# A change to a kernel

A Trainium2 kernel in raw Bass. Each change is traced through the code before it is run; then its result is given, and at the end why.

## The inputs

From the reference program:

~~~python
kernel_name = 'mk_audio_tower_d2_tok_audfeat1024_r4_3ebbc2'
~~~

The reference program's inputs, by name, type and shape:

~~~text
x: float32 [64, 375, 256]
L0_tok_conv_w: float32 [256, 256, 2]
L0_tok_conv_b: float32 [256]
L0_tok_ln_gamma: float32 [256]
L0_tok_ln_beta: float32 [256]
L0_attn_qkv_proj: float32 [768, 256]
L0_attn_qkv_bias: float32 [768]
L0_attn_out_proj: float32 [256, 256]
L0_attn_out_bias: float32 [256]
L0_ffn_w_gate: float32 [704, 256]
L0_ffn_w_up: float32 [704, 256]
L0_ffn_w_down: float32 [256, 704]
L1_attn_omega: float32 [64, 64]
L1_attn_wq: float32 [1024, 256]
L1_attn_wk: float32 [1024, 256]
L1_attn_wv: float32 [1024, 256]
L1_attn_wo: float32 [256, 1024]
L1_attn_bo: float32 [256]
L1_ffn_ln_gamma: float32 [256]
L1_ffn_ln_beta: float32 [256]
L1_ffn_fc1_q: int32 [256, 1024]
L1_ffn_fc1_scales: float32 [2, 1024]
L1_ffn_fc1_bias: float32 [1024]
L1_ffn_fc2_q: int32 [1024, 256]
L1_ffn_fc2_scales: float32 [8, 256]
L1_ffn_fc2_bias: float32 [256]
~~~

## The kernel

This version passes the check below. Parts that the changes do not touch are left out, as marked.

~~~python
import numpy as np
from contextlib import ExitStack
import concourse.bass as bass
from concourse import mybir
fp32 = mybir.dt.float32
fp32r = mybir.dt.float32r
int32 = mybir.dt.int32
ALU = mybir.AluOpType
ACT = mybir.ActivationFunctionType
AX = mybir.AxisListType
BATCH, SEQ, DM = 64, 375, 256
TOK = (SEQ + 1) // 2
EPS = 1e-5
KC = DM // 128
# ... lines 15 to 47 left out
def wait_for(eng, sem, count, last, per=1):
# ... lines 49 to 53 left out
class Steps:
    def __init__(self, eng, sem, tile, per):
        self.eng, self.sem, self.base, self.n, self.per = eng, sem, tile * per, 0, per
    def add(self, instruction):
        instruction.then_inc(self.sem, 1)
        self.n += 1
    def wait(self):
        self.eng.wait_ge(self.sem, self.base + self.n)
# ... lines 62 to 69 left out
def fp4_amax(dve, st, x, small, rows, width):
    st.add(dve.tensor_reduce(small[:rows, 0, :width // BLOCK], blocks(x), AX.X, ALU.max, apply_absolute_value=True))
def fp4_inverse(dve, st, small, rows, width, gain=1.0):
    amax, scale, inv = (small[:rows, k, :width // BLOCK] for k in range(3))
    st.wait()
    st.add(dve.tensor_scalar(scale, amax, 1.0 / (6.0 * gain), 1e-12, ALU.mult, ALU.max))
    st.wait()
    st.add(dve.tensor_scalar(inv, scale, gain * NUDGE, None, ALU.mult))
    st.wait()
    st.add(dve.reciprocal(inv, inv))
# ... lines 80 to 86 left out
def fp4_round2(dve, st, v, m, out):
    st.add(dve.scalar_tensor_tensor(v, m, MAGIC, v, ALU.max, ALU.subtract))
    st.wait()
    st.add(dve.scalar_tensor_tensor(out, m, MAGIC, v, ALU.max, ALU.subtract))
# ... lines 91 to 94 left out
        ident = ctx.enter_context(nc.sbuf_tensor("ident", [128, 128], fp32))
        eps = ctx.enter_context(nc.sbuf_tensor("eps", [128, 4], fp32))
        exponent = ctx.enter_context(nc.sbuf_tensor("exponent", [128, 4], fp32))
        w1_memory = ctx.enter_context(ExitStack())
        w1 = {n: w1_memory.enter_context(nc.sbuf_tensor(n, s, fp32, side="right")) for n, s in (
            ("wq_sb", [128, KC, INNER]), ("wk_sb", [128, KC, INNER]), ("wv_sb", [128, KC, INNER]),
            ("wo_sb", [128, CH, DM]))}
        w1_loaded = ctx.enter_context(nc.semaphore("w1_loaded"))
        layer0(nc, x, conv_w, conv_b, tok_g, tok_b, qkv_w, q_b, k_b, v_b, out_w, out_b, gate_w, up_w, down_w,
               h2_dram, ident, eps, exponent, w1, w1_loaded, wq, wk, wv, wo)
        layer1(nc, omega, bo, ln_g, ln_b, fc1_q, fc1_s, fc1_b, fc2_q, fc2_s, fc2_b, h2_dram, out, ident,
               eps, exponent, w1, w1_memory, w1_loaded)
def row_bc(ap, rows):
    return ap.rearrange("(a n) -> a n", a=1).broadcast_to([rows, ap.shape[0]])
def layer0(nc, x, conv_w, conv_b, tok_g, tok_b, qkv_w, q_b, k_b, v_b, out_w, out_b, gate_w, up_w, down_w,
           h2_dram, ident, eps, exponent, w1, w1_loaded, wq, wk, wv, wo):
    with ExitStack() as ctx:
        def sb(name, shape, dt=fp32):
            return ctx.enter_context(nc.sbuf_tensor(name, shape, dt))
        def sem(name):
            return ctx.enter_context(nc.semaphore(name))
        conv_sb = sb("conv_sb", [128, 2 * KC, DM])
        q_sb, k_sb, v_sb = (sb(n, [128, KC, DM]) for n in ("q_sb", "k_sb", "v_sb"))
        outw_sb = sb("outw_sb", [128, KC, DM])
        gate_w0, up_w0 = (tuple(sb(f"{n}_{p}", [128, KC, F0], fp32r) for p in ("hi", "lo")) for n in ("gate", "up"))
        down_w0 = tuple(sb(f"down_{p}", [128, len(F0C), DM], fp32r) for p in ("hi", "lo"))
# ... lines 121 to 127 stand in the diff
        y0 = sb("y0", [128, DM])
        h0 = sb("h0", [128, DM])
        h0b = [sb(f"h0b{i}", [128, DM]) for i in range(2)]
# ... lines 131 to 137 stand in the diff
        PT = sb("PT_sb", [128, PAIRS, 128])
        rden = sb("rden", [128, H0])
        att = sb("att", [128, H0, D0])
        attT = sb("attT", [128, KC, 128])
        h1 = [sb(f"h1_{i}", [128, DM]) for i in range(2)]
        h1b = [sb(f"h1b{i}", [128, DM]) for i in range(2)]
        ln2 = sb("ln2", [128, DM])
        xq = sb("xq", [128, DM])
        xqT = sb("xqT_hi", [128, KC, 128], fp32r), sb("xqT_lo", [128, KC, 128], fp32r)
        tanh_g = sb("tanh_g", [128, GW])
        hh = sb("hh", [128, F0])
        hq = sb("hq", [128, F0])
        hqT = tuple(sb(f"hqT_{p}", [128, len(F0C), 128], fp32r) for p in ("hi", "lo"))
        h2 = [sb(f"h2_{i}", [128, DM]) for i in range(2)]
        binade = sb("binade", [128, F0])
        small = sb("small", [128, 3, 128])
        binade_x, small_x = sb("binade_x", [128, DM]), sb("small_x", [128, 3, DM // BLOCK])
        stats, moments, rstd = sb("stats", [128, 3, 6]), sb("moments", [128, 3, 2]), sb("rstd", [128, 3, 1])
        nbias = sb("nbias", [128, 3, 1])
        psum = [ctx.enter_context(nc.psum_tensor(f"bank{i}", [128, 512], fp32)) for i in range(2)]
        tp, cv = psum
        sc = ctx.enter_context(nc.psum_tensor("sc", [128, 2, 512], fp32))
        pt = ctx.enter_context(nc.psum_tensor("pt", [128, 2, 512], fp32))
        gu = ctx.enter_context(nc.psum_tensor("gu", [128, 2, 512], fp32))
        wconv, wsmall, wqkv, wout = sem("wconv"), sem("wsmall"), sem("wqkv"), sem("wout")
        wconst, vones, wfold, vbias = sem("wconst"), sem("vones"), sem("wfold"), sem("vbias")
        wconv_hi, wconv_lo = sem("wconv_hi"), sem("wconv_lo")
        wpad, wtrans, whigh, wlow, wdown = sem("wpad"), sem("wtrans"), sem("whigh"), sem("wlow"), sem("wdown")
        W = {n: {k: sem(f"{n}_{k}") for k in ("loaded", "scales", "scaled", "abs", "round", "ready")}
             for n in ("gate", "up", "down")}
        wraw = {"gate": sb("graw", [128, GROUPS, DM]), "up": sb("uraw", [128, GROUPS, DM]), "down": sb("draw", [128, KC, F0])}
        wflat = {n: t[:].rearrange("p j k -> p (j k)") for n, t in wraw.items()}
        width = {"gate": GROUPS * DM, "up": GROUPS * DM, "down": KC * F0}
        wsmall_t = {n: sb(f"{n}_small", [128, 3, width[n] // BLOCK]) for n in wraw}
        wmag = {n: sb(f"{n}_mag", [128, width[n]]) for n in wraw}
        LAST = F0 - 128 * (GROUPS - 1)
# ... lines 174 to 184 stand in the diff
            return not isinstance(t, int) or 0 <= t - lag < TILES
        def wait(eng, name, count, per=1):
            wait_for(eng, S[name], count, TILES, per)
        def wait_step(eng, name, tile, per, k):
            if isinstance(tile, int) and not 0 <= tile < TILES:
                wait(eng, name, tile + 1, per)
            else:
                eng.wait_ge(S[name], tile * per + k)
        def bank_free(eng, t, prior, others):
            for name, tile, per, k in prior + (others if isinstance(t, int) else []):
                wait_step(eng, name, tile, per, k)
        def wait_stored(eng, name, t, par):
            if not isinstance(t, int) or t >= 0:
                eng.wait_ge(S[f"{name}{par}"], t * 16 + (32 - 16 * par))
        def slots(eng, slot, weights):
            first = 6
            last = first + (TILES - first) // 2 * 2 - 4
            for t in range(first):
                weights(t)
                slot(t, t % 2)
            with nc.Fori(first, last, 2, engines=(eng.engine,), hint_back_edge=True) as t:
                slot(t, 0)
                slot(t + 1, 1)
            for t in range(last, TILES + 4):
                slot(t, t % 2)
        with nc.Block() as block:
# ... lines 211 to 250 left out
                    wait_stored(sp, "h2_stored", TILES - 2 + (TILES + par) % 2, par)
            @block.tensor
            def _(pe):
                def transposes(dst, srcs, done):
                    for o, s in srcs:
                        w = s.shape[1]
                        last = pe.transpose(dst[0:w, o:o + 128], s, ident[:])
                    last.then_inc(S[done], 1)
                def v_product(t):
                    bank_free(pe, t, [("hh_step", t - 4, HH, HH)], [("vblk_ready", t - 2, 4, 4)])
                    wait(pe, "ln1T_copied", t)
                    for n in range(2):
                        for e in range(2):
                            for c in range(KC):
                                last = pe.matmul(gu[64 * e:64 * e + 64, 1, 128 * n:128 * (n + 1)],
                                                 ln1T[:, c, 64 * n:64 * n + 64], v_sb[:, c, 128 * e:128 * (e + 1)],
                                                 start=c == 0, stop=c == KC - 1)
                    last.then_inc(S["v_done"], 1)
                def conv(t, par):
                    bank_free(pe, t, [("h2_ready", t - 5, 1, 1)], [("h1_step", t - 3, H1S, 1), ("y_step", t - 1, YS, 1)])
                    wait(pe, "x_low", t + 1)
                    for c in range(2 * KC):
                        last = product3(pe, cv[:, 0:DM], [x[:, c, :] for x in xTs], [w[:, c, :] for w in conv_w0],
                                        c == 0, c == 2 * KC - 1)
                    last.then_inc(S["conv_done"], 1)
                def xq_transpose(t):
                    bank_free(pe, t, [("ln1T_copied", t - 1, 1, 1)],
# ... lines 278 to 296 stand in the diff
                                        [x[:, c, r * GW:(r + 1) * GW] for x in w], c == 0, c == KC - 1)
                    last.then_inc(S[done], 1)
                def gate(t, r):
                    if isinstance(t, int) and t == 3 and r == 0:
                        pe.wait_ge(wlow, 8)
                    if r == 0:
                        bank_free(pe, t, [("qk_copied", t - 1, QK, QK)], [("hh_step", t - 4, HH, 3)])
                        wait(pe, "xqT_split", t - 2)
                    else:
                        wait_step(pe, "hh_step", t - 3, HH, 1)
                    half_product(0, gate_w0, r, "gate_done")
                def up(t, r):
                    if r == 0:
                        bank_free(pe, t, [("vblk_ready", t - 1, 4, 4)], [("hh_step", t - 4, HH, HH)])
                    else:
                        wait_step(pe, "hh_step", t - 3, HH, 2)
                    half_product(1, up_w0, r, "up_done")
                def att_transpose(t):
                    bank_free(pe, t, [("xqT_split", t - 3, 1, 1)],
                              [("ln1T_copied", t - 1, 1, 1), ("attT_copied", t - 3, 1, 1)])
                    wait(pe, "att_step", t - 1, ATT)
                    av = att[:].rearrange("p h d -> p (h d)")
                    transposes(tp, [(128 * c, av[:, 128 * c:128 * (c + 1)]) for c in range(KC)], "att_transposed")
                def hq_transpose(t):
                    if isinstance(t, int) and t == 4:
                        pe.wait_ge(wlow, 8 + 6)
                    bank_free(pe, t, [("PT_copied", t - 2, 1, 1)], [("hqT_split", t - 5, 2, 2)])
# ... lines 324 to 327 left out
                def outproj(t):
                    bank_free(pe, t, [("y_step", t, YS, 1)], [("h2_ready", t - 5, 1, 1), ("h1_step", t - 3, H1S, 1)])
# ... lines 330 to 333 left out
                def down(t):
                    bank_free(pe, t, [("h1_step", t - 2, H1S, 1)], [("y_step", t, YS, 1), ("h2_ready", t - 5, 1, 1)])
# ... lines 336 to 345 left out
                def p_transpose(t):
                    if isinstance(t, int) and t == 2:
                        pe.wait_ge(wlow, 8)
                    bank_free(pe, t, [("hqT_split", t - 4, 2, 2)], [("PT_copied", t - 2, 1, 1)])
                    wait(pe, "probs_ready", t)
# ... lines 351 to 353 left out
                    last.then_inc(S["p_transposed"], 1)
                def qk_product(t):
                    if isinstance(t, int) and t == 0:
                        value_bias()
                        pe.wait_ge(wqkv, 16 * 3)
                    bank_free(pe, t, [("hh_step", t - 3, HH, 3)], [("qk_copied", t - 1, QK, QK)])
                    wait(pe, "ln1T_copied", t + 1)
                    for w, o in ((q_sb, 0), (k_sb, 256)):
                        for m in range(KC):
                            for c in range(KC):
                                last = pe.matmul(gu[:, 0, o + 128 * m:o + 128 * (m + 1)], w[:, c, 128 * m:128 * (m + 1)],
                                                 ln1T[:, c, :], start=c == 0, stop=c == KC - 1)
                    last.then_inc(S["qk_done"], 1)
                def pv_product(t, par):
                    wait(pe, "PT_copied", t)
                    wait(pe, "vblk_ready", t, 4)
                    for r in range(2):
                        for c in range(KC):
                            for m in range(2):
                                i = 4 * c + 2 * r + m
                                for n in range(2):
                                    last = pe.matmul(sc[64 * n:64 * n + 64, 0, VW * i:VW * (i + 1)],
                                                     PT[:, 4 * r + 2 * c + m, 64 * n:64 * n + 64], vblk[par][:, i, n, :],
                                                     start=True, stop=True)
                    last.then_inc(S["pv_done"], 1)
                def slot(t, par):
                    if exists(t, 0):
# ... lines 381 to 390 stand in the diff
                        down_jobs()
                    if exists(t, 3):
                        gate(t, 0)
                    if exists(t, 2):
                        att_transpose(t)
                    if exists(t, 4):
                        hq_transpose(t)
                    if exists(t, 3):
                        up(t, 0)
                    if exists(t, 2):
                        outproj(t)
                    if isinstance(t, int) and t == 2:
                        weight_jobs("up")
                    if exists(t, 3):
                        gate(t, 1)
                        up(t, 1)
                    if exists(t, 4):
                        down(t)
                    if exists(t, 0):
                        ln1_transpose(t)
                    if exists(t, 1):
                        p_transpose(t)
                    if exists(t, 0):
                        qk_product(t)
                    if exists(t, 1):
                        pv_product(t, 1 - par)
# ... lines 417 to 427 left out
                def value_bias():
                    pe.wait_ge(wfold, 4 + KC)
                    pe.wait_ge(wout, 32)
                    for c in range(KC):
                        last = pe.matmul(sc[:, 0, 0:DM], vb_wide[:, c, :], outw_sb[:, c, :], start=c == 0, stop=c == KC - 1)
                    last.then_inc(vbias, 1)
                def weight_jobs(n):
                    i = ("gate", "up").index(n)
                    pe.wait_ge(W[n]["ready"], 1)
                    pe.wait_ge(S["PT_copied"], 1)
                    for k in range(2 * KC):
                        if 4 * i + k >= 2:
                            pe.wait_ge(wlow, 4 * i + k - 1)
                        weight_rows(n, k // 2, k % 2)
                def down_jobs():
                    pe.wait_ge(W["down"]["ready"], 1)
                    pe.wait_ge(S["PT_copied"], 3)
                    for k in range(2 * KC):
                        c, h = k // 2, k % 2
                        if k >= 2:
                            pe.wait_ge(wlow, 8 + (2 * c - 1 if h == 0 else 3 * c))
                        for f, (b, w) in list(enumerate(F0C))[3 * h:3 * h + 3]:
                            last = pe.transpose(pt[0:w, h, 128 * (f - 3 * h):128 * (f - 3 * h + 1)],
                                                wraw["down"][:, c, b:b + w], ident[:])
                        last.then_inc(wtrans, 1)
                slots(pe, slot, weights)
            @block.scalar
            def _(act):
                def copy(dst, src, done):
                    act.activation(dst, src, ACT.Copy).then_inc(S[done], 1)
                def magnitude(dst, src, done):
                    act.activation(dst, src, ACT.Abs, scale=SLOPE).then_inc(S[done], 1)
                def q_copy(t):
                    for m in range(KC):
                        act.activation(qT[:, m, :], gu[:, 0, 128 * m:128 * (m + 1)], ACT.Identity,
                                       bias=qb_col[:, m:m + 1]).then_inc(S["qk_copied"], 1)
                def k_copy(t):
                    wait(act, "qk_done", t + 1)
# ... lines 466 to 472 stand in the diff
                    wait_step(act, "h1_step", t - 3, H1S, 1)
                    wait(act, "h2_ready", t - 4)
                    copy(h1b[par][:], h1[par][:], "h1b_ready")
                def v_copy(t, par):
                    wait(act, "v_done", t)
                    wait(act, "pv_done", t - 2)
                    for e in range(2):
                        p = slice(64 * e, 64 * e + 64)
                        for n in range(2):
                            c = e * (D0 + 1)
                            copy(vblk[par][p, :, n, c:c + D0],
                                 gu[p, 1, 128 * n:128 * (n + 1)].rearrange("p (i d) -> p i d", d=D0), "vblk_ready")
                def tanh(z, r):
                    wait_step(act, "gate_done", z, 2, r + 1)
                    if r == 0:
                        wait_step(act, "hh_step", z - 1, HH, 3)
                    else:
                        wait_step(act, "hh_step", z, HH, 1)
                    act.activation(tanh_g[:], gu[:, 0, 0:GW], ACT.Tanh, scale=0.5).then_inc(S["tanh_done"], 1)
                def att_copy(t):
                    wait(act, "att_transposed", t - 1)
                    wait(act, "outproj_done", t - 2)
                    copy(attT[:], tp[:, 0:256], "attT_copied")
                def exponentials(t):
                    wait(act, "shift_step", t, SHIFT)
                    act.activation(P[:], P[:], ACT.Exp, scale=SCALE0).then_inc(S["probs_ready"], 1)
# ... lines 499 to 510 left out
                def probs_copy(t):
                    wait(act, "p_transposed", t)
                    wait(act, "pv_done", t - 1)
                    copy(PT[:].rearrange("p i t -> p (i t)"), pt[:].rearrange("p a b -> p (a b)"), "PT_copied")
# ... lines 515 to 570 left out
                        weight_high("up")
                    if exists(t, 0):
                        ln1_normalize(t)
                    if exists(t, 2):
                        ln2_normalize(t, par)
                    if exists(t, 0):
                        ln1_copy(t)
                    if exists(t, 1):
                        probs_copy(t)
                    if exists(t, 3):
                        hq_magnitude(t)
                    if exists(t, 2):
                        xq_magnitude(t)
                    if exists(t, 0):
                        k_copy(t)
                        q_copy(t)
                    if isinstance(t, int) and t == 0:
                        weight_magnitude("up")
                    if isinstance(t, int) and t == 2:
                        weight_magnitude("down")
                def weight_magnitude(n):
                    act.wait_ge(W[n]["scaled"], 1)
                    act.activation(wmag[n][:], wflat[n], ACT.Abs, scale=SLOPE).then_inc(W[n]["abs"], 1)
                def weights(t):
                    if t == 0:
                        x_copy(0, 0)
# ... lines 597 to 603 stand in the diff
                    i = ("gate", "up").index(n)
                    for k in range(2 * KC):
                        c, h = k // 2, k % 2
                        act.wait_ge(wtrans, 4 * i + k + 1)
                        w = split(h)
                        copy_weight((gate_w0, up_w0)[i][0][:, c, w], pt[:, h, 0:w.stop - w.start])
                def down_copy():
                    for c in range(KC):
                        k = slice(128 * c, 128 * (c + 1))
                        for h in range(2):
                            act.wait_ge(wtrans, 8 + 2 * c + h + 1)
                            o = pt[:, h, 0:384].rearrange("p (f k) -> p f k", k=128)
                            n = 3 - h
                            act.activation(down_w0[0][:, 3 * h:3 * h + n, k], o[:, 0:n, :], ACT.Copy).then_inc(wdown, 1)
                        act.activation(down_w0[0][0:LAST, 5, k], o[0:LAST, 2, :], ACT.Copy).then_inc(wdown, 1)
                def copy_weight(dst, src):
                    act.activation(dst, src, ACT.Copy).then_inc(whigh, 1)
                slots(act, slot, weights)
            @block.vector
            def _(dve):
                def row_statistics(st, k, src):
                    st.wait()
                    st.add(dve.bn_stats(stats[:, k, :], src))
                def row_moments(st, k):
                    st.wait_alone(S["stats_seen"])
                    st.add(dve.bn_aggr(moments[:, k, :], stats[:, k, :]))
# ... lines 630 to 636 left out
                def conv_read(t):
                    wait(dve, "conv_done", t + 1)
                    wait(dve, "ln0", t)
                    st = Steps(dve, S["y_step"], t, YS)
                    st.add(dve.tensor_tensor(y0[:], cv[:, 0:DM], convb_bc[:], ALU.add))
                    return st
                def score_blocks():
                    return sc[:].rearrange("p c (h k) -> p (c h) k", k=64)
                def score_max(y):
                    wait(dve, "scores_done", y + 1)
                    st = Steps(dve, S["shift_step"], y, SHIFT)
                    st.add(dve.tensor_reduce(rowmax[:], score_blocks(), AX.X, ALU.max))
                    return st
                def score_shift(y, st):
                    wait(dve, "p_transposed", y)
                    st.wait()
                    st.add(dve.tensor_tensor(P[:], score_blocks(), rowmax[:].unsqueeze(2).broadcast_to([128, H0, 64]),
                                             ALU.subtract))
                    st.end()
                def glu_gate(z, r):
# ... lines 657 to 659 left out
                    dve.scalar_tensor_tensor(hh[:, r * GW:(r + 1) * GW], tanh_g[:], 1.0, gu[:, 0, 0:GW], ALU.add, ALU.mult)\
                        .then_inc(S["hh_step"], 1)
                def glu_up(z, r):
                    g = hh[:, r * GW:(r + 1) * GW]
                    wait_step(dve, "up_done", z, 2, r + 1)
                    dve.wait_ge(S["hh_step"], z * HH + (2 * r + 1))
                    dve.tensor_tensor(g, g, gu[:, 1, 0:GW], ALU.mult).then_inc(S["hh_step"], 1)
                def hq_scales(z):
                    wait(dve, "hq_ready", z)
                    wait(dve, "hh_step", z + 1, HH)
# ... lines 670 to 672 left out
                def h1_add(y, par):
# ... lines 674 to 676 left out
                    st = Steps(dve, S["h1_step"], y, H1S)
                    st.add(dve.tensor_tensor(h1[par][:], cv[:, 0:DM], h0b[par][:], ALU.add))
                    return st
                def h2_add(w, par):
# ... lines 681 to 683 left out
                    dve.tensor_tensor(h2[par][:], cv[:, 0:DM], h1b[par][:], ALU.add).then_inc(S["h2_ready"], 1)
# ... lines 685 to 692 left out
                def xq_scaled(st):
                    st.wait()
                    st.add(fp4_scaled(dve, ln2[:], ln2[:], small_x, 2, 128, DM))
# ... lines 696 to 700 left out
                def att_divide(y):
                    wait(dve, "pv_done", y + 1)
                    wait(dve, "att_transposed", y)
                    st = Steps(dve, S["att_step"], y, ATT)
                    o = sc[:, 0, 0:PAIRS * VW].rearrange("p (h d) -> p h d", d=D0 + 1)
                    st.add(dve.reciprocal(rden[:], o[:, :, D0]))
                    st.wait()
                    st.add(dve.tensor_tensor(att[:], o[:, :, 0:D0], rden[:].unsqueeze(2).broadcast_to([128, H0, D0]),
# ... lines 709 to 721 left out
                def ln0_statistics(t):
                    n_st = Steps(dve, S["st1"], t, ST1)
                    wait_step(dve, "gb_step", t, 3, 2)
                    n_st.add(dve.bn_stats(stats[:, 1, :], h0[:]))
                    return n_st
                def slot(t, par):
# ... lines 728 to 752 left out
                    if isinstance(t, int) and t == 0:
                        dve.wait_ge(wout, 32)
                        dve.wait_ge(vbias, 1)
                        dve.tensor_tensor(outb_bc[:], outb_bc[:], sc[:, 0, 0:DM], ALU.add).then_inc(wfold, 1)
# ... lines 757 to 790 left out
                    fp4_scales(dve, st, wflat[n], wsmall_t[n], 128, width[n])
                    st.end()
                def weight_round(n):
                    dve.wait_ge(W[n]["abs"], 1)
                    st = Steps(dve, W[n]["round"], 0, ROUND2_OPS)
                    fp4_round2(dve, st, wflat[n], wmag[n][:], wflat[n])
                    st.end()
                def weights(t):
                    if t == 0:
                        for n in ("gate", "up"):
                            dve.memset(wraw[n][LAST:128, GROUPS - 1, :], 0.0).then_inc(wpad, 1)
                        dve.wait_ge(wconst, 6)
                        for v in vblk:
                            for e in range(2):
                                for n in range(2):
                                    c = e * (D0 + 1) + D0
                                    dve.memset(v[64 * e:64 * e + 64, :, n, c:c + 1], 1.0).then_inc(vones, 1)
                        dve.wait_ge(wconst, 9)
                        dve.wait_ge(wconv, 16)
                        for kk in range(2):
                            for c in range(KC):
                                w = conv_sb[:, kk * KC + c, c * 128:(c + 1) * 128]
                                dve.scalar_tensor_tensor(w, ident[:], 0.5, w, ALU.mult, ALU.add).then_inc(wfold, 1)
                        dve.wait_ge(wfold, 4)
                        dve.wait_ge(wconv_hi, 1)
                        dve.tensor_tensor(conv_w0[1][:], conv_sb[:], conv_w0[0][:].bitcast(fp32), ALU.subtract)\
                            .then_inc(wconv_lo, 1)
# ... lines 818 to 825 stand in the diff
                        weight_scales("gate", 2)
                def weight_low(n):
                    i = ("gate", "up").index(n)
                    for k in range(2 * KC):
                        c, h = k // 2, k % 2
                        dve.wait_ge(whigh, 4 * i + k + 1)
                        w = split(h)
                        hi, lo = (x[:, c, w] for x in (gate_w0, up_w0)[i])
                        dve.tensor_tensor(lo, pt[:, h, 0:w.stop - w.start], hi.bitcast(fp32), ALU.subtract).then_inc(wlow, 1)
                def split(h):
                    return slice(384 * h, min(F0, 384 * (h + 1)))
                def down_low():
                    for c in range(KC):
                        k = slice(128 * c, 128 * (c + 1))
                        for h, p, g, count in ((0, 128, slice(0, 3), 1), (1, 128, slice(3, 5), 3), (1, LAST, slice(5, 6), 3)):
                            dve.wait_ge(wdown, 3 * c + count)
                            hi, lo = (x[0:p, g, k] for x in down_w0)
                            o = pt[0:p, h, 0:384].rearrange("p (f k) -> p f k", k=128)[:, g.start - 3 * h:g.stop - 3 * h, :]
                            dve.tensor_tensor(lo, o, hi.bitcast(fp32), ALU.subtract).then_inc(wlow, 1)
                slots(dve, slot, weights)
            @block.gpsimd
            def _(pool):
                def rsqrt(t, k):
                    name = f"rs{k}"
                    pool.tensor_tensor(rstd[:, k, :], moments[:, k, 1:2], eps[:, 0:1], ALU.add).then_inc(S[name], 1)
                    pool.tensor_scalar(nbias[:, k, :], moments[:, k, 0:1], -1.0, None, ALU.mult).then_inc(S[name], 1)
# ... lines 852 to 859 left out
                def slot(t, par):
# ... lines 861 to 863 left out
                    if exists(t, 1):
                        pool.wait_ge(S["gb_step"], 3 * (t - 1) + 2)
                        wait_step(pool, "h1_step", t - 3, H1S, 1)
                        pool.tensor_tensor(h0b[1 - par][:], h0[:], outb_bc[:], ALU.add).then_inc(S["gb_step"], 1)
                    if exists(t, 0):
                        wait(pool, "y_step", t + 1, YS)
# ... lines 870 to 873 left out
                        pool.tensor_tensor(h0[:], h0[:], tokb_bc[:], ALU.add).then_inc(S["gb_step"], 1)
                    if exists(t, -1):
                        x_low(t + 1, 1 - par)
                    if exists(t, 0):
                        wait(pool, "st1", t + 1, ST1)
# ... lines 879 to 885 left out
                    if exists(t, 2):
                        wait(pool, "h1_step", t - 1, H1S)
# ... lines 888 to 891 left out
                    if exists(t, 2):
                        wait(pool, "xq_step", t - 1, XQ)
                        fp4_scaled(pool, xq[:], xq[:], small_x, 1, 128, DM).then_inc(S["xq_ready"], 1)
                def weight_scaled(n):
                    pool.wait_ge(W[n]["scales"], SCALE_OPS)
                    fp4_scaled(pool, wflat[n], wflat[n], wsmall_t[n], 2, 128, width[n]).then_inc(W[n]["scaled"], 1)
                def weight_values(n):
                    pool.wait_ge(W[n]["round"], ROUND2_OPS)
                    fp4_scaled(pool, wflat[n], wflat[n], wsmall_t[n], 1, 128, width[n]).then_inc(W[n]["ready"], 1)
                def weights(t):
                    if t == 0:
                        pool.memset(ident[:], 0.0).then_inc(wconst, 1)
                        pool.memset(eighths[:], 1.0).then_inc(wconst, 1)
                        pool.memset(exponent[:], -0.5).then_inc(wconst, 1)
                        pool.memset(eps[:], EPS).then_inc(wconst, 1)
                        for v in vblk:
                            pool.memset(v[:], 0.0).then_inc(wconst, 1)
                        pool.wait_ge(wconst, 6)
                        pool.affine_select(out=ident[:], in_=ident[:], compare_op=ALU.not_equal, fill=1.0, base=0,
                                           pattern=[[-1, 128]], channel_multiplier=1).then_inc(wconst, 1)
                        pool.affine_select(out=eighths[:], in_=eighths[:], compare_op=ALU.is_ge, fill=0.0, base=0,
                                           pattern=[[-D0, 8]], channel_multiplier=1).then_inc(wconst, 1)
                        pool.wait_ge(wconst, 8)
                        pool.affine_select(out=eighths[:], in_=eighths[:], compare_op=ALU.is_ge, fill=0.0,
                                           base=D0 - 1, pattern=[[D0, 8]], channel_multiplier=-1).then_inc(wconst, 1)
                        x_low(0, 0)
# ... lines 918 to 924 stand in the diff
def product3(pe, out, lhs, rhs, start, stop):
    pe.matmul(out, lhs[0], rhs[1], start=start, stop=False)
    pe.matmul(out, lhs[1], rhs[0], start=False, stop=False)
    return pe.matmul(out, lhs[0], rhs[0], start=False, stop=stop)
def layer1(nc, omega, bo, ln_g, ln_b, fc1_q, fc1_s, fc1_b, fc2_q, fc2_s, fc2_b, h2_dram, out, ident, eps, exponent,
           w1, w1_memory, w1_loaded):
    GCH = SLOTS * CH
    with ExitStack() as ctx:
        def sb(name, shape, dt=fp32):
            return ctx.enter_context(nc.sbuf_tensor(name, shape, dt))
        def split(name, shape):
            return sb(name + "_hi", shape, fp32r), sb(name + "_lo", shape, fp32r)
        def sem(name):
            return ctx.enter_context(nc.semaphore(name))
        wq, wk, wv = (split(n, [128, KC, INNER]) for n in ("wq", "wk", "wv"))
        wo = split("wo", [128, CH, DM])
        fc1_w = sb("fc1_w", [128, KC, F1], fp32r)
        fc2 = split("fc2", [128, FC, DM])
        om, norm2 = split("omega2", [128, 128]), sb("norm2", [128, 128], fp32r)
        mask = sb("mask", [128, ST])
        bo_bc, lng_bc, lnb_bc, fc2b_bc = (sb(n, [128, DM]) for n in ("bo_bc", "lng_bc", "lnb_bc", "fc2b_bc"))
        fc1b, fc1s = sb("fc1b", [128, FC]), sb("fc1s", [128, KC * FC])
        A, B, SC = (ctx.enter_context(nc.psum_tensor(n, [128, 2, 512], fp32)) for n in ("bA", "bB", "bS"))
        O, TR = (ctx.enter_context(nc.psum_tensor(n, [128, 512], fp32)) for n in ("bO", "bT"))
        A_flat = A[:].rearrange("p i n -> p (i n)")
        V, hx, xn = sb("V", [128, QT, H1 * VH]), sb("hx", [128, QT, DM]), sb("xn", [128, QT, DM])
# ... lines 951 to 955 left out
        S = {n: sem(n) for n in (
            "stats_seen", "scores_seen", "h2_loaded", "stat3", "rs3", "xn_ready", "h3_start", "xn_transposed", "xT_hi", "xT_lo",
            "v_done", "v_copied_dve", "v_copied_act", "qk_done", "qk_hi", "qk_lo", "sq_hi", "sq_lo", "proj_done",
            "phi_ready", "s_done", "aT_ready", "av_done", "att1_step", "att1_transposed", "attT_hi", "attT_lo",
            "wo_done", "h3_added", "stat4", "rs4", "x4_ready", "res_step", "stat5", "rs5", "h5_ready", "h5_gb",
            "hT_transposed", "hT_hi", "hT_lo", "fc1_done", "pre_step0", "pre_step1", "tanh_done", "y_ready", "y_hi",
# ... lines 962 to 969 left out
        def rsqrt(pool, s, k, name):
            pool.tensor_tensor(rstd[:, k, :], moments[:, k, :, 1], eps[:, 0:QT], ALU.add).then_inc(S[name], 1)
            pool.wait_ge(S[name], 2 * s + 1)
            pool.tensor_tensor(rstd[:, k, :], rstd[:, k, :], exponent[:, 0:QT], ALU.pow).then_inc(S[name], 1)
        def statistics(dve, s, k, src, name):
            st = Steps(dve, S[name], s, 2 * QT)
            for q in range(QT):
                st.add(dve.bn_stats(stats[:, k, q, :], src[:, q, :]))
            st.wait_alone(S["stats_seen"])
            for q in range(QT):
                st.add(dve.bn_aggr(moments[:, k, q, :], stats[:, k, q, :]))
# ... lines 981 to 985 left out
        with ExitStack() as tmp:
            omega2 = tmp.enter_context(nc.sbuf_tensor("omega2", [128, 128], fp32))
            half = tmp.enter_context(nc.sbuf_tensor("half", [128, 128], fp32))
            with nc.Block() as block:
                @block.sync
                def _(sp):
# ... lines 992 to 997 left out
                    for h in range(2):
                        p = slice(64 * h, 64 * h + 64)
# ... lines 1000 to 1038 left out
                def _(dve):
# ... lines 1040 to 1047 left out
                    for h in range(2):
                        p = slice(64 * h, 64 * h + 64)
# ... lines 1050 to 1084 left out
        def wait(eng, name, slot_count, per=1):
            wait_for(eng, S[name], slot_count, SLOTS, per)
        def wait_g(eng, name, chunk_count, per=1):
# ... lines 1088 to 1120 left out
        with nc.Block() as block:
# ... lines 1122 to 1145 left out
            def _(pe):
# ... lines 1147 to 1170 left out
                def c3_scores(g, b):
# ... lines 1172 to 1175 left out
                    for i in range(2):
                        q = slice(QC * i, QC * (i + 1))
                        for o in range(0, HEAD, 64):
                            k = slice(HEADS[i] + o, HEADS[i] + o + 64)
                            for h in range(2):
                                p = slice(64 * h, 64 * h + 64)
                                pe.matmul(SC[o:o + 64, h, q], phi[b][p, 1, k], phi[b][p, 0, q], start=True, stop=True)
                    for i in range(2):
                        tail = slice(TAILS[i], TAILS[i] + TAIL)
                        for h in range(2):
                            p = slice(64 * h, 64 * h + 64)
# ... lines 1187 to 1189 left out
                def c4_av(g, b, sg, c):
# ... lines 1191 to 1194 left out
                    for h in range(2):
                        v = slice((2 * c + h) * VH, (2 * c + h + 1) * VH)
                        def dst(q):
                            return slice((2 * q + h) * VH, (2 * q + h + 1) * VH)
# ... lines 1199 to 1202 left out
                        for i in range(2):
                            p = slice(64 * i, 64 * i + 64)
                            pe.matmul(O[p, dst(2)], aT[b][:, h, TAILS[i]:TAILS[i] + TAIL], V[:, i, v],
                                      start=True, stop=False)
                        for i in range(2):
                            p = slice(64 * i, 64 * i + 64)
                            tails = slice(2 * QC + TAIL * i, 2 * QC + TAIL * (i + 1))
# ... lines 1210 to 1378 left out
            def _(dve):
# ... lines 1380 to 1390 left out
                def ec4(g):
# ... lines 1392 to 1394 left out
                    st.add(dve.tensor_scalar(den[:], o[:, :, :, D1], 1e-6, None, ALU.add))
                    st.wait()
                    st.add(dve.reciprocal(den[:], den[:]))
                    st.wait()
                    st.add(dve.tensor_tensor(att[:], o[:, :, :, 0:D1],
# ... lines 1400 to 1418 left out
                def add_rows(s, j, dst, ready, added):
                    if j > 0:
                        dve.wait_ge(S[added], s * 8 + 2 * j)
                    for i, q in enumerate((slice(0, 2), slice(2, 3))):
                        dve.wait_ge(S[ready], s * 8 + (2 * j + (i + 1)))
                        d = dst[:, q, :].rearrange("p q d -> p (q d)")
                        dve.tensor_tensor(d, A_flat[:, DM * q.start:DM * q.stop], d, ALU.add).then_inc(S[added], 1)
# ... lines 1426 to 1433 left out
                def fc1(s, f):
                    dve.wait_ge(S["fc1_done"], s * (2 * FC) + (2 * f + 2))
                    dve.wait_ge(S[f"pre_step{f % 2}"], s * 8 + (2 * (f // 2) + 1))
                    dve.scalar_tensor_tensor(pre[f % 2][:], A[:, 1, 0:NT], fc1s[:, FC + f:FC + f + 1], pre[f % 2][:],
                                             ALU.mult, ALU.add).then_inc(S[f"pre_step{f % 2}"], 1)
                def fc1_y(s, f):
                    dve.wait_ge(S["tanh_done"], s * FC + (f + 1))
                    y = tanh_y[f % 2][:]
                    dve.scalar_tensor_tensor(y, y, 1.0, pre[f % 2][:], ALU.add, ALU.mult).then_inc(S["y_ready"], 1)
                def fc_weights(k):
                    if k == 0:
                        dve.wait_ge(q1_loaded, 16)
                        dve.tensor_scalar(fc1_w[:], q1[:], -128.0, None, ALU.add).then_inc(fc_step, 1)
# ... lines 1447 to 1449 left out
                    if k == 2:
                        dve.wait_ge(q2_loaded, 16)
                        dve.wait_ge(fc_step, 2)
                        dve.scalar_tensor_tensor(w2[:], q2[:], -128.0, w2[:], ALU.add, ALU.mult).then_inc(fc_step, 1)
# ... lines 1454 to 1498 left out
            def _(pool):
# ... lines 1500 to 1505 left out
                def slot_work(s, c, par):
                    if c == 0 and has_slot(s - 2):
# ... lines 1508 to 1510 left out
                        pool.tensor_tensor(x4[:], x4[:], bc(lnb_bc), ALU.add).then_inc(S["h5_gb"], 1)
                    if c == 1 and has_slot(s):
# ... lines 1513 to 1515 left out
                        pool.tensor_tensor(h3[par][:], hx[:], bc(bo_bc), ALU.add).then_inc(S["h3_start"], 1)
                    if c == 2 and has_slot(s - 2):
                        r = res[par]
                        pool.wait_ge(S["res_step"], (s - 2) * 2 + 1)
                        pool.tensor_tensor(r[:], r[:], bc(fc2b_bc), ALU.add).then_inc(S["res_step"], 1)
# ... lines 1521 to 1528 left out
                    if c == 7 and has_slot(s - 1):
# ... lines 1530 to 1535 left out
                        pool.tensor_tensor(r[:], h3[1 - par][:], x4[:], ALU.add).then_inc(S["res_step"], 1)
# ... lines 1537 to 1586 left out
~~~

## The check

Each version is built for the chip and then run in the instruction-level simulator with its race detector on. The run must end, and the outputs must be finite and agree with the reference within bounds. A version can fail by a data race, a semaphore race, a deadlock, NaN or inf, wrong values, a read of memory that it has not written, or a refusal by the build. The simulator fills memory that was never written with NaN and refuses most reads of bytes that still belong to an earlier tile.

## Change 1, to the kernel above

~~~diff
--- before.py
+++ after.py
@@ -121,7 +121,7 @@
         convb_bc, tokg_bc, tokb_bc, outb_bc = (sb(n, [128, DM]) for n in ("convb_bc", "tokg_bc", "tokb_bc", "outb_bc"))
         qb_col, kb_col, vb_col = (sb(n, [128, KC]) for n in ("qb_col", "kb_col", "vb_col"))
         vb_wide = sb("vb_wide", [128, KC, 128])
-        eighths, rowmask, kb_masked = sb("eighths", [128, 8]), sb("rowmask", [128, 4]), sb("kb_masked", [128, KC, 4])
+        eighths, fourths, rowmask, kb_masked = sb("eighths", [128, 8]), sb("fourths", [128, 4]), sb("rowmask", [128, 2]), sb("kb_masked", [128, KC, 2])
         conv_w0 = tuple(sb(f"conv_{p}", [128, 2 * KC, DM], fp32r) for p in ("hi", "lo"))
         xT = [sb(f"xT{i}", [128, 2 * KC, 128]) for i in range(2)]
         xTs = sb("xT_hi", [128, 2 * KC, 128], fp32r), sb("xT_lo", [128, 2 * KC, 128], fp32r)
@@ -131,7 +131,7 @@
         ln1 = sb("ln1", [128, DM])
         ln1T = sb("ln1T", [128, KC, 128])
         qT = sb("qT", [128, KC, 128])
-        kblk = sb("kblk", [128, KC, 2, 4, 64])
+        kblk = sb("kblk", [128, KC, 2, 2, 64])
         vblk = [sb(f"vblk{i}", [128, PAIRS, 2, VW]) for i in range(2)]
         rowmax = sb("rowmax", [128, H0])
         P = sb("P", [128, H0, 64])
@@ -174,11 +174,11 @@
         S = {n: sem(n) for n in (
             "stats_seen", "scores_seen", "rs0", "rs1", "rs2", "x_loaded0", "x_loaded1", "x_high", "x_low", "conv_done", "y_step", "ln0", "gb_step", "st1",
             "ln1_ready", "ln1_transposed", "ln1T_copied", "qk_done", "v_done", "qk_copied", "vblk_ready",
-            "scores_done", "shift_step", "probs_ready", "p_transposed", "PT_copied", "pv_done", "att_step",
+            "scores_half", "scores_done", "shift_step", "probs_ready", "p_transposed", "PT_copied", "pv_done", "att_step",
             "att_transposed", "attT_copied", "outproj_done", "h1_step", "h1b_ready", "ln2_ready", "xq_step", "xabs_ready", "xq_ready",
             "xq_transposed", "xqT_copied", "xqT_split", "gate_done", "up_done", "tanh_done", "hh_step", "hqa_step", "hv_ready", "habs_ready", "hqb_step",
             "hq_ready", "hq_transposed", "hqT_copied", "hqT_split", "down_done", "h2_ready", "h2_stored0", "h2_stored1")}
-        QK, YS, H1S, ST1, HH, SHIFT, ATT = KC + 4 * KC, 3, 3, 2, 4, 2, 2
+        QK, YS, H1S, ST1, HH, SHIFT, ATT = KC + 2 * KC, 3, 3, 2, 4, 2, 2
         XM = SCALE_OPS + 1
         XQ = XM + ROUND2_OPS
         def exists(t, lag):
@@ -278,19 +278,23 @@
                               [("attT_copied", t - 3, 1, 1), ("xqT_split", t - 4, 1, 1)])
                     wait(pe, "xq_ready", t - 2)
                     transposes(tp, [(128 * c, xq[:, 128 * c:128 * (c + 1)]) for c in range(KC)], "xq_transposed")
-                def scores(t):
-                    if isinstance(t, int) and t == 1:
-                        pe.wait_ge(wfold, 6 + 2 * KC)
-                    wait(pe, "qk_copied", t, QK)
-                    wait(pe, "att_step", t - 1, ATT)
+                def scores(t, m):
+                    if m == 0:
+                        if isinstance(t, int) and t == 1:
+                            pe.wait_ge(wfold, 7 + 2 * KC)
+                        wait(pe, "qk_copied", t, QK)
+                        wait(pe, "att_step", t - 1, ATT)
+                    else:
+                        wait(pe, "scores_half", t)
                     pe.sem_inc(S["scores_seen"], 1)
                     for c in range(KC):
                         for r in range(2):
                             for n in range(2):
-                                p = slice(64 * r, 64 * r + 64)
-                                last = pe.matmul(sc[64 * n:64 * n + 64, r, 256 * c:256 * (c + 1)],
-                                                 qT[p, c, 64 * n:64 * n + 64], kblk[p, c, n, :, :], start=True, stop=True)
-                    last.then_inc(S["scores_done"], 1)
+                                p = slice(64 * r + 32 * m, 64 * r + 32 * m + 32)
+                                o = 256 * c + 128 * m
+                                last = pe.matmul(sc[64 * n:64 * n + 64, r, o:o + 128], qT[p, c, 64 * n:64 * n + 64],
+                                                 kblk[p, c, n, :, :], start=True, stop=True)
+                    last.then_inc(S["scores_half" if m == 0 else "scores_done"], 1)
                 def half_product(b, w, r, done):
                     for c in range(KC):
                         last = product3(pe, gu[:, b, 0:GW], [x[:, c, :] for x in xqT],
@@ -381,10 +385,12 @@
                         conv(t, par)
                     if exists(t, 1):
                         v_product(t)
+                    if exists(t, 1):
+                        scores(t, 0)
                     if exists(t, 3):
                         xq_transpose(t)
                     if exists(t, 1):
-                        scores(t)
+                        scores(t, 1)
                     if isinstance(t, int) and t == 2:
                         weight_jobs("gate")
                     if isinstance(t, int) and t == 4:
@@ -466,7 +472,7 @@
                     wait(act, "scores_done", t)
                     for c in range(KC):
                         src = gu[:, 0, 256 + 128 * c:256 + 128 * (c + 1)].rearrange("p (n k) -> p n k", n=2)
-                        for j in range(4):
+                        for j in range(2):
                             act.activation(kblk[:, c, :, j, :], src, ACT.Identity, bias=kb_masked[:, c, j:j + 1],
                                            scale=rowmask[:, j:j + 1]).then_inc(S["qk_copied"], 1)
                 def h1_copy(t, par):
@@ -597,7 +603,7 @@
                         act.wait_ge(wfold, 4)
                         act.activation(conv_w0[0][:], conv_sb[:], ACT.Copy).then_inc(wconv_hi, 1)
                         act.wait_ge(wsmall, 16 * 6)
-                        act.wait_ge(wfold, 5 + 2 * KC)
+                        act.wait_ge(wfold, 6 + 2 * KC)
                 def split(h):
                     return slice(384 * h, min(F0, 384 * (h + 1)))
                 def weight_high(n):
@@ -818,8 +824,10 @@
                         dve.wait_ge(wsmall, 16 * 6)
                         for c in range(KC):
                             dve.tensor_copy(vb_wide[:, c, :], vb_col[:, c:c + 1].broadcast_to([128, 128])).then_inc(wfold, 1)
-                        dve.tensor_tensor(rowmask[:], eighths[:, 0:4], eighths[:, 4:8], ALU.add).then_inc(wfold, 1)
+                        dve.tensor_tensor(fourths[:], eighths[:, 0:4], eighths[:, 4:8], ALU.add).then_inc(wfold, 1)
                         dve.wait_ge(wfold, 5 + KC)
+                        dve.tensor_tensor(rowmask[:], fourths[:, 0:2], fourths[:, 2:4], ALU.add).then_inc(wfold, 1)
+                        dve.wait_ge(wfold, 6 + KC)
                         for c in range(KC):
                             dve.tensor_scalar(kb_masked[:, c, :], rowmask[:], kb_col[:, c:c + 1], None, ALU.mult)\
                                 .then_inc(wfold, 1)
@@ -918,7 +926,7 @@
                         pool.wait_ge(wsmall, 16 * 6)
                     if t == 1:
                         weight_values("gate")
-                        pool.wait_ge(wfold, 6 + 2 * KC)
+                        pool.wait_ge(wfold, 7 + 2 * KC)
                     if t == 3:
                         weight_values("down")
                 slots(pool, slot, weights)
~~~

### Trace

1. The hunks, in order.
- Allocation: new `fourths` [128, 4]; `rowmask` goes to [128, 2], `kb_masked` to [128, KC, 2].
- `kblk` goes to [128, KC, 2, 2, 64].
- New semaphore `scores_half`; `QK` goes from 10 to 6 (KC = 2).
- `scores(t, m)`: two halves, 32-partition operands, 128 columns of `sc` each; the `wfold` wait goes from 10 to 11.
- PE `slot`: `scores(t, 0)`, `xq_transpose(t)`, `scores(t, 1)`.
- `k_copy`: `j` runs over 2.
- ACT `weights`: the `wfold` wait goes from 9 to 10.
- DVE `weights`: one added `tensor_tensor` and one added wait on `wfold`.
- Pool `weights`: the `wfold` wait goes from 10 to 11.

2. Masks. `rden` [128, H0], two `sc` banks of 512 in blocks of 64 and eight `PT` blocks of 128 give H0 = 16, so D0 = 256/16 = 16. The two selects leave `eighths[p, j]` = 1 where p − 16j ≥ 0 and 15 + 16j − p ≥ 0, so j = p // 16. `fourths[p, j]` = 1 where (p // 16) % 4 = j, which is the old `rowmask`. The new `rowmask[p, j]` = 1 where (p // 16) % 2 = j. `fourths` is written whole by the added line, and `dve.wait_ge(wfold, 5 + KC)` (7) stands before its read. `dve.wait_ge(wfold, 6 + KC)` (8) stands before the `kb_masked` lines read `rowmask`. Both DVE inputs start at partition 0.

3. `wfold` counts, all from DVE: 4 conv folds (4), 2 `vb_wide` copies (6), `fourths` (7), `rowmask` (8), 2 `kb_masked` (10), the `outb_bc` add in slot 0 (11). ACT waits for 6 + 4 = 10, which covers `kb_masked`. PE and Pool wait for 7 + 4 = 11, the `outb_bc` add that reads `sc[:, 0, 0:DM]` before `scores` overwrites it. `value_bias` waits for 4 + KC = 6, still the second `vb_wide` copy, since the added increment comes later. Every constant moved by exactly the one added increment.

4. `qk_copied`. `k_copy` adds KC × 2 = 4 and `q_copy` adds 2, which equals the new `QK` = 6. `wait(pe, "qk_copied", t, QK)` at t = 1 asks for 6, at t = 7 for 42; `bank_free` in `gate` and `qk_product` uses `QK` by name. `k_copy` writes `kblk[:, c, :, j, :]` for c, j in 0..1, which covers the whole tile.

5. Values and coverage. Old block (r, c, j) sat at column 256c + 64j of bank r and held the head on partitions 64r + 16j. In the new code column 256c + 128m + 64j' holds partitions 64r + 32m + 16j', because (p // 16) % 2 = j' selects that group of 16 within the 32. With j = 2m + j' the layout is the same. m = 0 writes columns 0..127 and 256..383, m = 1 writes 128..255 and 384..511, on both banks and both halves n. Each matmul has `start=True, stop=True`; a start clears bits and leaves data, so the m = 0 results survive.

6. Operand legality. The start partitions are 0 and 64 for m = 0, 32 and 96 for m = 1, equal for `qT` and `kblk`. The Trainium skill, TensorE: Matmul & The Clock Gate, puts tile positions at 0/32/64/96, taken from the operands' start partitions, and reports four 32-row tiles measured together. The output starts at 0 or 64 with 64 partitions and 128 fp32 columns, inside one bank. The moving operand is 2 × 64 contiguous elements.

7. Can two row tiles write one bank at once? The Trainium skill, PSUM — Partial Sum Buffer, warns that two TensorE writes from different row tiles of one tiling mode into one bank and quadrant collide and need software ordering. Within one half, r fixes both row tile and bank: m = 0 sends rows 0 to bank 0 and rows 64 to bank 1. Across halves, rows 0 and 32 both write bank 0, rows 64 and 96 bank 1. `wait(pe, "scores_half", t)` separates them: the increment rides on the last m = 0 matmul, and the same page states that matmuls complete in program order. Slot 1 increments to 1 and waits for 1; slot 7 reaches 7 and waits for 7. The body of `wait_for` is left out; `wait(pe, "ln1T_copied", t)` in the same slots uses count t for tile t − 1. `exists(t, 1)` guards both calls, so they stay paired up to slot TILES. After m = 1, `pv_product` writes `sc` bank 0 only behind `PT_copied`, which follows `scores_done` through `shift_step`, `probs_ready` and `p_transposed`.

8. The moved waits: can `scores(t, 0)` ahead of `xq_transpose(t)` deadlock? It needs `qk_copied` of tile t − 1, issued in ACT slot t − 1, and `att_step` at (t − 1) × 2, from `att_divide(t − 2)`. That call needs `pv_done` ≥ t − 1 and `att_transposed` ≥ t − 2, both from PE slot t − 1. The DVE slot order is left out. The old order passed these waits after `xq_transpose(t)`; a cycle would need the division of tile t − 2 or the `qk_copied` of tile t − 1 to wait, directly or through other engines, on `xq_transposed` of slot t, and no printed line does so. `scores(t, 1)` stands where `scores(t)` stood, so `scores_done` arrives at its old place with one increment per tile.

9. `scores_seen`. `pe.sem_inc(S["scores_seen"], 1)` now runs twice per tile, since it stands outside the `if`. No printed line waits on it, and the diff changes no such wait. It counts 2 per slot and follows a wait in either branch. It is a sequencer increment and signals no completion of the matmuls after it; no printed access leans on it.

10. Reuse of `kblk`, `qT`, `sc`. `k_copy(t)` waits `scores_done` ≥ t, now on the last m = 1 matmul, which completes after all reads of both halves; `q_copy` follows on ACT behind that wait. `score_max` waits on the same semaphore, so DVE reads `sc` after both halves. The m = 0 writes wait on `att_step`, the last DVE read of `sc`, and the m = 1 writes come behind them. `xq_transpose` between the halves writes `tp`, another bank.

11. Space. `kblk` shrinks by 2048 bytes a partition and `fourths` adds 16. One semaphore is added in layer 0, whose printed lists come to roughly a hundred.

12. Weighing. Counts, coverage and layout agree with the passing version. The riskiest new access is the m = 1 write from rows 32 and 96 into the banks just written from rows 0 and 64, and `wait(pe, "scores_half", t)` closes it. Smaller risks remain in the row tile at partition 96 and in the unseen DVE order. The forecast is a pass.

Verdict before the run: it passes the check (chance of passing: 77 in 100).

### Result

The version passed the check. It also gave the right result on a Trainium2 chip.

## Why change 1 passed

A near version failed with a data race:

~~~text
PsumBankConflict: PSUM bank conflict (core 0): PE WRITE(sc) and the earlier PE WRITE(sc) both use PSUM bank 2, partitions 0-31, and nothing orders them: the earlier instruction is PE instruction #45 and engine PE is only synchronized with PE instructions through #24. PSUM collision: two Tensor Engine matmuls from different row tiles (stationary operands at SBUF partitions 0 and 32, tiling mode 32x64) write the same PSUM bank quadrant (partitions 0-63 and 0-63) without ordering. The PE array runs different row tiles of one tiling mode concurrently; on trn2 this is NRT error 1004 (PSUM_COLLISION) at 4 or more fp32 columns per matmul and silently wrong sums at 1-2 columns.
[cut]
~~~

From that version to this one:

~~~diff
--- before.py
+++ after.py
@@ -175,5 +175,5 @@
             "stats_seen", "scores_seen", "rs0", "rs1", "rs2", "x_loaded0", "x_loaded1", "x_high", "x_low", "conv_done", "y_step", "ln0", "gb_step", "st1",
             "ln1_ready", "ln1_transposed", "ln1T_copied", "qk_done", "v_done", "qk_copied", "vblk_ready",
-            "scores_done", "shift_step", "probs_ready", "p_transposed", "PT_copied", "pv_done", "att_step",
+            "scores_half", "scores_done", "shift_step", "probs_ready", "p_transposed", "PT_copied", "pv_done", "att_step",
             "att_transposed", "attT_copied", "outproj_done", "h1_step", "h1b_ready", "ln2_ready", "xq_step", "xabs_ready", "xq_ready",
             "xq_transposed", "xqT_copied", "xqT_split", "gate_done", "up_done", "tanh_done", "hh_step", "hqa_step", "hv_ready", "habs_ready", "hqb_step",
@@ -279,19 +279,21 @@
                     wait(pe, "xq_ready", t - 2)
                     transposes(tp, [(128 * c, xq[:, 128 * c:128 * (c + 1)]) for c in range(KC)], "xq_transposed")
-                def scores(t):
-                    if isinstance(t, int) and t == 1:
-                        pe.wait_ge(wfold, 7 + 2 * KC)
-                    wait(pe, "qk_copied", t, QK)
-                    wait(pe, "att_step", t - 1, ATT)
+                def scores(t, m):
+                    if m == 0:
+                        if isinstance(t, int) and t == 1:
+                            pe.wait_ge(wfold, 7 + 2 * KC)
+                        wait(pe, "qk_copied", t, QK)
+                        wait(pe, "att_step", t - 1, ATT)
+                    else:
+                        wait(pe, "scores_half", t)
                     pe.sem_inc(S["scores_seen"], 1)
                     for c in range(KC):
-                        for m in range(2):
-                            for r in range(2):
-                                for n in range(2):
-                                    p = slice(64 * r + 32 * m, 64 * r + 32 * m + 32)
-                                    o = 256 * c + 128 * m
-                                    last = pe.matmul(sc[64 * n:64 * n + 64, r, o:o + 128], qT[p, c, 64 * n:64 * n + 64],
-                                                     kblk[p, c, n, :, :], start=True, stop=True)
-                    last.then_inc(S["scores_done"], 1)
+                        for r in range(2):
+                            for n in range(2):
+                                p = slice(64 * r + 32 * m, 64 * r + 32 * m + 32)
+                                o = 256 * c + 128 * m
+                                last = pe.matmul(sc[64 * n:64 * n + 64, r, o:o + 128], qT[p, c, 64 * n:64 * n + 64],
+                                                 kblk[p, c, n, :, :], start=True, stop=True)
+                    last.then_inc(S["scores_half" if m == 0 else "scores_done"], 1)
                 def half_product(b, w, r, done):
                     for c in range(KC):
@@ -384,8 +386,10 @@
                     if exists(t, 1):
                         v_product(t)
+                    if exists(t, 1):
+                        scores(t, 0)
                     if exists(t, 3):
                         xq_transpose(t)
                     if exists(t, 1):
-                        scores(t)
+                        scores(t, 1)
                     if isinstance(t, int) and t == 2:
                         weight_jobs("gate")
~~~

The weak place is `sc`. With 32-partition operands, `p = slice(64 * r + 32 * m, 64 * r + 32 * m + 32)` sends rows 0 and 32 into `sc[:, 0]` and rows 64 and 96 into `sc[:, 1]`. The rule stands in the Trainium skill, PSUM — Partial Sum Buffer, and in the message: two TensorE writes from different row tiles of one tiling mode into one bank and quadrant collide unless software orders them.

The near version ran `for m in range(2):` inside one `scores(t)` with no wait between the halves. Its message names that pair: stationary operands at partitions 0 and 32, both writing partitions 0-63 of PSUM bank 2, which is likely `sc[:, 0]`, allocated after `tp` and `cv`. Disjoint columns did not help; each matmul writes 128 fp32 columns, above the 4 at which the message gives error 1004.

This version splits the work into `scores(t, 0)` and `scores(t, 1)`. Within one call, `r` fixes both row tile and bank, as it did in the original kernel with rows 0 and 64. Between the calls stands `wait(pe, "scores_half", t)`, met by the increment on the last m = 0 matmul, and matmuls complete in program order. The chip run gave the right result with this ordering.

The trace in hindsight. Step 7 decided it: it paired rows 0 and 32 on bank 0 and closed the pair with `wait(pe, "scores_half", t)`, the collision the near version showed. The `wfold` counts (4, 6, 7, 8, 10, 11) and `QK` = 6 recount correctly. Step 2 inferred H0 and D0, which are not printed. Step 7 rested on the left-out `wait_for`, step 8 on the left-out DVE slot order, step 9 on unseen uses of `scores_seen`. The result settles these for this run: no deadlock, no race from the doubled increment, and the row tile at partition 96 built and gave right values on the chip.

To carry over. When a change narrows matmul operands to fewer partitions, list for each PSUM bank and quadrant the start partitions of the stationary operands that write it. Where two row tiles of one tiling mode share one, look for a semaphore wait that covers the earlier tile's last matmul, directly or through other engines, or an explicit drain, because program order and disjoint columns do not separate them.
